# A change to a kernel

A Trainium2 kernel in raw Bass. Each change is traced through the code before it is run; then its result is given, and at the end why.

## The inputs

From the reference program:

~~~python
kernel_name = 'mk_gps_d1_gnn_r16_95bb1b'
~~~

The reference program's inputs, by name, type and shape:

~~~text
x: float32 [3125, 256]
src: int32 [100000]
dst: int32 [100000]
edge_attr_16: float32 [100000, 16]
L0_gnn_W_l: float32 [256, 256]
L0_gnn_b_l: float32 [256]
L0_gnn_W_r: float32 [256, 256]
L0_gnn_b_r: float32 [256]
L0_gnn_W_e: float32 [256, 16]
L0_gnn_att: float32 [4, 64]
L0_gnn_bias: float32 [256]
L0_mix_Wq: float32 [4, 256, 256]
L0_mix_Wk: float32 [4, 256, 256]
L0_mix_Wv: float32 [4, 256, 256]
L0_mix_Wo: float32 [4, 256, 256]
L0_mix_bo: float32 [4, 256]
L0_mix_ln1_g: float32 [4, 256]
L0_mix_ln1_b: float32 [4, 256]
L0_mix_W1: float32 [4, 256, 1024]
L0_mix_b1: float32 [4, 1024]
L0_mix_W2: float32 [4, 1024, 256]
L0_mix_b2: float32 [4, 256]
L0_mix_ln2_g: float32 [4, 256]
L0_mix_ln2_b: float32 [4, 256]
L0_ffn_Wr: float32 [256, 8]
L0_ffn_W1s: float32 [256, 1024]
L0_ffn_b1s: float32 [1024]
L0_ffn_W2s: float32 [1024, 256]
L0_ffn_b2s: float32 [256]
L0_ffn_W1p: float32 [8, 256, 1024]
L0_ffn_b1p: float32 [8, 1024]
L0_ffn_W2p: float32 [8, 1024, 256]
L0_ffn_b2p: float32 [8, 256]
~~~

## The kernel

This version passes the check below. Parts that the changes do not touch are left out, as marked.

~~~python
from contextlib import ExitStack
import numpy as np
import concourse.bass as bass
from concourse import mybir
F32 = mybir.dt.float32
I32 = mybir.dt.int32
U32 = mybir.dt.uint32
ALU = mybir.AluOpType
ACT = mybir.ActivationFunctionType
AX = mybir.AxisListType
N, D = 3125, 256
P = 125
NT = N // P
GT = 5
NG = NT // GT
# ... lines 16 to 21 left out
TE = 128
NTE = -(-E // TE)
NOWHERE = 1 << 20
WN = 112
NW = -(-N // WN)
GH = 4
HD = D // GH
GW = HD + 2
# ... lines 30 to 41 left out
ITEMS = 128 * CH
# ... lines 43 to 49 left out
WEIGH, SUM, ADD = 10, 11, 12
# ... lines 51 to 57 left out
EPS = 1e-5
# ... lines 59 to 74 left out
def layer_norm(v, s, tag, n, src, dst, st, mv, ve, rstd):
    v.sem_inc(s[tag + "_seen"], 1)
    for j in range(GT):
        v.bn_stats(st[:, j, :], src(j)).then_inc(s[tag + "_stats"], 1)
    v.wait_ge(s[tag + "_stats"], GT * n + GT)
    v.sem_inc(s[tag + "_seen"], 1)
    for j in range(GT):
        v.bn_aggr(mv[:, j, :], st[:, j, :]).then_inc(s[tag + "_aggr"], 1)
    v.wait_ge(s[tag + "_aggr"], GT * n + GT)
    v.tensor_scalar(ve[:, :], mv[:, :, 1], EPS, None, ALU.add).then_inc(s[tag + "_vareps"], 1)
    v.wait_ge(s[tag + "_rstd"], n + 1)
    for j in range(GT):
        v.tensor_scalar(dst(j), src(j), mv[:, j, 0:1], rstd[:, j:j + 1],
                        ALU.subtract, ALU.mult).then_inc(s[tag + "_out"], 1)
def rstd_side(p, s, tag, n, ve, rstd, mhalf):
    p.wait_ge(s[tag + "_vareps"], n + 1)
    p.tensor_tensor(rstd[:, :], ve[:, :], mhalf[:, :], ALU.pow).then_inc(s[tag + "_rstd"], 1)
def all_stats(v, s, tag, src, st, mv, ve, ready=None):
    for t in range(NT):
        if ready and t % GT == 0:
            ready(t // GT)
        v.bn_stats(st[:, t, :], src(t)).then_inc(s[tag + "_stats"], 1)
    v.wait_ge(s[tag + "_stats"], NT)
    for t in range(NT):
        v.bn_aggr(mv[:, t, :], st[:, t, :]).then_inc(s[tag + "_aggr"], 1)
    v.wait_ge(s[tag + "_aggr"], NT)
    v.tensor_scalar(ve[:, :], mv[:, :, 1], EPS, None, ALU.add).then_inc(s[tag + "_vareps"], 1)
    v.wait_ge(s[tag + "_rstd"], 1)
def normalised(v, s, tag, g, src, dst, mv, rstd):
    for t in range(g * GT, (g + 1) * GT):
        v.tensor_scalar(dst(t), src(t), mv[:, t, 0:1], rstd[:, t:t + 1], ALU.subtract, ALU.mult).then_inc(s[tag + "_out"], 1)
def row(x, g, j):
    return x[:, g * GT + j, :] if isinstance(g, int) else x[:, bass.ds(g * GT + j, 1), :].rearrange("p a d -> p (a d)")
def picked(a, l):
# ... lines 109 to 115 stand in the diff
        def ps(name, shape):
            return c.enter_context(nc.psum_tensor(name, shape, F32))
        KE = sb("m_ke", [P, NT, D])
        HT = sb("m_ht", [128, KC, N])
        H2 = sb("m_h2", [128, KC, GN])
        N2 = sb("m_n2", [P, GT, D])
        HID = sb("m_hid", [128, FC, GN])
        QE = sb("m_qe", [P, 2, GT, D])
        QH = HID[0:P, :, :].rearrange("p f n -> p (f n)")[:, 0:3 * GT * D].rearrange("p (g j d) -> p g j d", g=3, d=D)
        wqkv = sb("m_wqkv", [128, KC, 3 * D])
        wo = sb("m_wo", [128, KC, D])
        w1 = sb("m_w1", [128, KC, FF])
        w2 = sb("m_w2", [128, FC, D])
        ln2 = sb("m_ln2", [128, 2, KC])
        b1 = sb("m_b1", [128, FC])
        bias = sb("m_bias", [P, 2, D])
        ones = sb("m_ones", [128, 128])
        st = sb("m_st", [P, GT, 6])
        mv = sb("m_mv", [P, GT, 2])
# ... lines 135 to 144 stand in the diff
        qsum = sb("m_qsum", [P, NG, GT * MH])
        qrec = sb("m_qrec", [P, NG, GT * MH])
        KM = sb("m_kmax", [P, D])
        KG = sb("m_kgroup", [P, 2, D])
        KS = sb("m_ksum", [P, GT, D])
        KX = KS
        kcol = sb("m_kcol", [128, KC])
        kdiag = sb("m_kdiag", [128, KC, 128])
        KH = sb("m_kh", [128, KC, D])
        KB = sb("m_kb", [128, KC, D])
        CT = sb("m_ct", [128, KC, 128])
        rk = sb("m_rk", [128, KC])
        MO = sb("m_mo", [128, KC, D])
        pH = ps("m_pH", [128, 4, 512])
# ... lines 159 to 161 left out
        block = c.enter_context(nc.Block())
# ... lines 163 to 179 left out
        def _(sp):
            def load_ln1(l):
                sp.dma_start(ln1[:, 0, :], picked(w["ln1_g"], l)).then_inc(s["m_ln1_w"], 16)
                sp.dma_start(ln1[:, 1, :], picked(w["ln1_b"], l)).then_inc(s["m_ln1_w"], 16)
# ... lines 184 to 195 left out
            sp.sem_inc(s["m_ln1_w"], 32)
# ... lines 197 to 201 left out
                load_attn(l + 1)
                sp.wait_ge(s["m_o_out"], PER_O * l + PER_O + 2)
                load_ff(l + 1)
            sp.wait_ge(s["m_ksums"], DEPTH)
            sp.wait_ge(s["m_xx"], 16 * NG)
            for g in range(NG):
                tiles = slice(g * GT, (g + 1) * GT)
                sp.dma_start(KE[:, tiles, :], xx_d[:, tiles, :]).then_inc(s[f"m_whole{g}"], 16)
            for g in range(NG):
                sp.wait_ge(s[f"m_whole{g}"], 16)
        @block.gpsimd
        def _(p):
            p.memset(mhalf[:, :], -0.5).then_inc(s["m_const"], 1)
            p.memset(ones[:, :], 1.0).then_inc(s["m_const"], 1)
# ... lines 216 to 223 stand in the diff
                rows = slice(g * GN, (g + 1) * GN) if isinstance(g, int) else bass.ds(g * GN, GN)
                p.dma_start(parts[:, 0, :, :], group(x, g)).then_inc(s["m_parts"], 16)
                p.dma_start(parts[:, 1, :, :], group(xn_d, g)).then_inc(s["m_parts"], 16)
                p.dma_start(parts[:, 2, :, :], sums_d[rows, :].rearrange("(t p) d -> p t d", p=P)).then_inc(s["m_parts"], 16)
            def summed(g, n):
                p.wait_ge(s["m_parts"], 48 * n + 48)
                p.sem_inc(s["m_seen"], 1)
                p.tensor_tensor(parts[:, 0, :, :], parts[:, 0, :, :], parts[:, 1, :, :], ALU.add).then_inc(s["m_sum"], 1)
                p.wait_ge(s["m_sum"], 2 * n + 1)
                p.tensor_tensor(parts[:, 0, :, :], parts[:, 0, :, :], parts[:, 2, :, :], ALU.add).then_inc(s["m_sum"], 1)
                p.wait_ge(s["m_sum"], 2 * n + 2)
                p.sem_inc(s["m_seen"], 1)
                p.dma_start(group(xx_d, g), parts[:, 0, :, :]).then_inc(s["m_xx"], 16)
            parts_of(0)
            p.wait_ge(s["m_zero"], 1)
            p.dma_start(xg_d.rearrange("(c p) d -> p c d", p=128),
                        zero[:, :].unsqueeze(1).broadcast_to([128, xg_d.shape[0] // 128, D])).then_inc(s["m_zeroed"], 16)
            def rstd_of(n):
                rstd_side(p, s, "m_ln", n, ve, rstd, mhalf[:, 0:GT])
            def next_parts(g):
                p.wait_ge(s["m_xx"], 16 * g)
                p.sem_inc(s["m_seen"], 1)
# ... lines 246 to 280 left out
        def _(pe):
            def cols(g, j):
                return slice((g * GT + j) * P, (g * GT + j + 1) * P) if isinstance(g, int) else bass.ds((g * GT + j) * P, P)
            def transposes(n, src, ready, count, outs):
# ... lines 285 to 287 left out
                for k in range(KC):
                    for j in range(GT):
                        ins = pe.transpose(pT[:, GT * k + j, 0:P], src(j)[:, k * 128:(k + 1) * 128], ident[0:P, 0:P])
# ... lines 291 to 302 left out
            def context(l, g, first, last, q_turned):
                pe.wait_ge(s["m_kexp"], NG * l + g + 1)
                for j in range(GT):
                    f, e = first and j == 0, last and j == GT - 1
                    n_, k_ = row(KK, g, j), row(KE, g, j)
# ... lines 308 to 354 left out
            with pe.Fori(0, DEPTH) as l:
                def ln1_turned(g):
                    transposes(PER_T * l + FILL_LN1[g], lambda j: row(KK, g, j), "m_ln_out", 50 * l + LN1_DONE[g], PER_O * l)
                def q_turned(g):
                    transposes(PER_T * l + FILL_Q[g], lambda j: queries(g)[:, j, :], "m_qn", NG * l + g + 1, PER_O * l)
                def k_max_turned():
                    pe.wait_ge(s["m_kmax"], l + 1)
                    for k in range(KC):
                        ins = pe.transpose(pO0[:, k * 128:k * 128 + P], KM[:, k * 128:(k + 1) * 128], ident[0:P, 0:P])
# ... lines 364 to 408 left out
                    pe.wait_ge(s["m_o_out"], PER_O * l + m + 1)
                    pe.matmul(pO[m], CT[:, m, :], wo[:, m, :], start=True, stop=True).then_inc(s["m_o_full"], 1)
                pe.wait_ge(s["m_o_out"], PER_O * l + 4)
                attn_out(l, 0, OUT_FIRST, 0)
                attn_out(l, 1, OUT_ATTN(0), 1)
                transposes(T2(l, 0), lambda j: N2[:, j, :], "m_ln_out", 50 * l + 45, PER_O * l + OUT_ATTN(0) + GT)
                pe.wait_ge(s["m_ff_w"], 16 * FF_DMAS * l + 16 * FF_DMAS)
                for g in range(NG - 1):
                    if g:
                        attn_out(l, g + 1, OUT_ATTN(g), 1)
                    hidden(l, g)
                    transposes(T2(l, g + 1), lambda j: N2[:, j, :], "m_ln_out", 50 * l + 10 * g + 50, PER_O * l + OUT_ATTN(g) + GT)
                    mlp_out(l, g, OUT_MLP(g), 0)
                hidden(l, NG - 1)
# ... lines 423 to 428 stand in the diff
                        u = NT * n + g * GT + j
                        a.wait_ge(s["m_kq_full"], TILES * l + u + 1)
                        a.activation(queries(g)[:, j, :] if n else row(KE, g, j), pH[0:P, ROWS_OF(u), 0:D], ACT.Copy).then_inc(s["m_kq_act"], 1)
                def q_exp(g):
                    a.wait_ge(s["m_qless"], NG * l + g + 1)
                    a.activation(queries(g), queries(g), ACT.Exp, scale=QK_SCALE).then_inc(s["m_qexp"], 1)
                def k_exp(g):
                    a.wait_ge(s["m_ksub"], NG * l + g + 1)
                    kg = KE[:, g * GT:(g + 1) * GT, :]
                    a.activation(kg, kg, ACT.Exp, scale=QK_SCALE).then_inc(s["m_kexp"], 1)
                for g in range(NG):
                    rows_out(0, g, range(GT))
                rows_out(1, 0, range(GT))
                rows_out(1, 1, (0, 1, 2, 3))
# ... lines 443 to 471 left out
        def _(v):
            def norm(n, src, dst):
                layer_norm(v, s, "m_ln", n, src, dst, st, mv, ve, rstd)
# ... lines 475 to 486 left out
            def q_less(l, g):
# ... lines 488 to 490 left out
                v.tensor_tensor(by_heads(queries(g)), by_heads(queries(g)), qmax[:, :].unsqueeze(2).broadcast_to([P, GT * MH, MD]),
                                ALU.subtract).then_inc(s["m_qless"], 1)
# ... lines 493 to 513 left out
                v.wait_ge(s["m_qexp"], NG * l + g + 1)
                v.tensor_reduce(qsum[:, g, :], by_heads(queries(g)), AX.X, ALU.add).then_inc(s["m_qsum"], 1)
                v.wait_ge(s["m_qsum"], NG * l + g + 1)
                v.reciprocal(qrec[:, g, :], qsum[:, g, :]).then_inc(s["m_qrec"], 1)
            def add_rows(l, g, base, parity, which, n):
                x = XS[:, g * GT:(g + 1) * GT, :] if isinstance(g, int) else XS[:, bass.ds(g * GT, GT), :]
                v.tensor_tensor(x, x, bias[:, which, :].unsqueeze(1).broadcast_to([P, GT, D]), ALU.add).then_inc(s["m_biased"], 1)
                v.wait_ge(s["m_biased"], 2 * NG * l + n + 1)
                v.sem_inc(s["m_bias_seen"], 1)
                for j in range(GT):
                    v.wait_ge(s["m_o_full"], PER_O * l + base + j + 1)
                    x = row(XS, g, j)
                    v.tensor_tensor(x, x, pO[(j + parity) % 2][0:P, :], ALU.add).then_inc(s["m_o_out"], 1)
            def norm_after(l, g, n, base, dst):
                v.wait_ge(s["m_o_out"], PER_O * l + base + GT + 2)
# ... lines 529 to 554 stand in the diff
                    out_transposed(PER_T * l + FILL_LN1[g], group_cols(g), ln1)
                def q_out(g):
                    out_transposed(PER_T * l + FILL_Q[g], group_cols(g))
                def k_less(g):
                    if g == 0:
                        v.wait_ge(s["m_kmax_rows"], l + 1)
                        v.sem_inc(s["m_k_seen"], 1)
                    kg = KE[:, g * GT:(g + 1) * GT, :]
                    v.tensor_tensor(kg, kg, pO0[0:P, 256:512].unsqueeze(1).broadcast_to([P, GT, D]), ALU.subtract).then_inc(s["m_ksub"], 1)
                ln1_out(0)
                ln1_out(1)
                v.wait_ge(s["m_o_out"], PER_O * l + 2)
                norm(2 * NG * l, lambda j: row(XS, NG - 1, j), lambda j: row(KK, NG - 1, j))
                ln1_out(2)
                ln1_out(3)
# ... lines 570 to 579 left out
                for k in range(KC):
                    v.tensor_scalar(kdiag[:, k, :], ident[:, :], kcol[:, k:k + 1], None, ALU.mult).then_inc(s["m_kdiag"], 1)
# ... lines 582 to 602 left out
                for k in range(KC):
                    v.tensor_scalar(KB[:, k, :], pH[:, 2, 0:D], ln1[:, 1, k:k + 1], None, ALU.mult).then_inc(s["m_kb"], 1)
                v.wait_ge(s["m_moment"], l + 1)
                v.wait_ge(s["m_kb"], KC * l + KC)
                v.sem_inc(s["m_k_seen"], 1)
                for k in range(KC):
                    v.scalar_tensor_tensor(out=KH[:, k, :], in0=pH[:, k, 0:D], scalar=ln1[:, 0, k:k + 1], in1=KB[:, k, :],
# ... lines 610 to 626 left out
                def whole(g, base):
                    v.wait_ge(s["m_o_out"], PER_O * l + base + GT + 2)
                    v.wait_ge(s[f"m_whole{g}"], 16)
                    x, rest = XS[:, g * GT:(g + 1) * GT, :], KE[:, g * GT:(g + 1) * GT, :]
                    v.tensor_tensor(x, x, rest, ALU.add).then_inc(s["m_added"], 1)
                    v.wait_ge(s["m_added"], g + 1)
                def ln1_after(g):
                    if last:
                        whole(g, OUT_MLP(g))
                    norm_after(l, g, 10 * l + 2 * g + 3, OUT_MLP(g), lambda j: row(KK, g, j))
# ... lines 637 to 641 left out
                    out_transposed(T2(l, g + 1), to_h2, ln2)
                    add_rows(l, g, OUT_MLP(g), 0, 1, 2 * g + 2)
                ff_group(0, True)
                if last:
                    for g in range(1, NG - 1):
                        ff_group(g, False)
                else:
                    with v.Fori(1, NG - 1) as g:
                        ff_group(g, False)
                ln1_after(NG - 2)
                add_rows(l, NG - 1, OUT_LAST, 1, 1, 2 * NG - 1)
                if last:
                    whole(NG - 1, OUT_LAST)
                    norm(2 * NG * DEPTH, lambda j: row(XS, NG - 1, j), lambda j: row(KK, NG - 1, j))
# ... lines 656 to 662 stand in the diff
        def kept(name, shape, dt=F32):
            return keep.enter_context(nc.sbuf_tensor(name, shape, dt))
        XRW = kept("g_xr", [128, NW, GD])
        SRCX = kept("g_srcx", [TE, ITEMS], I32)
        DLX = kept("g_dlx", [TE, ITEMS])
        WP = kept("g_wp", [1, ITEMS // IG], I32)
        attx = kept("g_attx", [128, GD])
        we = kept("g_we", [ED, GD])
        bias = kept("g_bias", [WN, D])
        with ExitStack() as c:
            XL = c.enter_context(nc.sbuf_tensor("p_xl", [WN, NW, GD], F32))
            XT = c.enter_context(nc.sbuf_tensor("p_xt", [128, KC, NW * WN], F32))
            wlr = c.enter_context(nc.sbuf_tensor("p_wlr", [128, KC, 2, GD], F32))
            blr = c.enter_context(nc.sbuf_tensor("p_blr", [WN, 2, GD], F32))
            attb = c.enter_context(nc.sbuf_tensor("p_attb", [128, D], F32))
            st = c.enter_context(nc.sbuf_tensor("p_st", [P, NT, 6], F32))
            mv = c.enter_context(nc.sbuf_tensor("p_mv", [P, NT, 2], F32))
# ... lines 680 to 685 stand in the diff
                return c.enter_context(nc.sbuf_tensor(name, shape, dt))
            ends_i = sb("i_ends_i", [NW, 2, NTE], I32)
            below = sb("i_below", [NW, 2, NTE])
            wbase = sb("i_wbase", [NW, 2])
            counts = sb("i_counts", [NW, 2])
            nitems = sb("i_nitems", [NW, 1])
            evens = sb("i_evens", [NW, NTE // 2 + 1])
            wide = sb("i_wide", [NW, 2, 128])
            one28 = sb("i_one28", [NW, 128])
            upto = sb("i_upto", [NW, NW])
            inum = sb("i_inum", [128, CH])
            lane = sb("i_lane", [128, NW])
            tab = sb("i_tab", [128, 3, NW])
            shift = sb("i_shift", [128, NW])
# ... lines 700 to 724 left out
            pN = c.enter_context(nc.psum_tensor("i_pN", [128, 512], F32))
            pX = [pT[0:TE, 4 * n, :] for n in range(2)]
            block = c.enter_context(nc.Block())
            @block.sync
            def _(sp):
                def x_group(q):
                    sp.dma_start(XS[:, q * GT:(q + 1) * GT, :], x[:, q * GT:(q + 1) * GT, :]).then_inc(s[f"p_x{q}"], 16)
# ... lines 732 to 776 left out
            def _(a):
                def x_group(q):
                    a.dma_start(XS[:, q * GT:(q + 1) * GT, :], x[:, q * GT:(q + 1) * GT, :]).then_inc(s[f"p_x{q}"], 16)
# ... lines 780 to 785 left out
                for q in range(NG):
                    a.wait_ge(s["p_t_full"], q + 1)
                    for k in range(KC):
                        ins = a.activation(XT[:, k, q * GN:(q + 1) * GN].rearrange("p (j n) -> p j n", j=GT), pT[:, GT * k:GT * k + GT, 0:P], ACT.Copy)
                    ins.then_inc(s["p_t_out"], 1)
                    a.wait_ge(s["p_ln_out"], GT * q + GT)
                    a.dma_start(xn_d[:, q * GT:(q + 1) * GT, :], XS[:, q * GT:(q + 1) * GT, :]).then_inc(s["p_xn_d"], 16)
                    for w in range(READY[q], READY[q + 1]):
                        a.wait_ge(s["p_lr"], w + 1)
                        a.activation(XL[:, w, :], pP[0:WN, w % 4, 0:GD], ACT.Copy).then_inc(s["p_xl"], 1)
                a.wait_ge(s["i_ea"], 32)
                a.dma_start(eat_d[0:128, :], eaT[:, :]).then_inc(s["i_ea_out"], 16)
                a.dma_start(ea_d[0:128, :], ea[:, :]).then_inc(s["i_ea_out"], 16)
                for n in range(CH):
                    a.wait_ge(s["i_x"], CH + n + 1)
                    a.activation(DLX[:, n * 128:(n + 1) * 128], pX[(CH + n) % 2], ACT.Copy).then_inc(s["i_dl_out"], 1)
                a.wait_ge(s["i_ea_out"], 32)
                a.wait_ge(s["p_xn_d"], 16 * NG)
            @block.gpsimd
# ... lines 805 to 811 stand in the diff
                p.iota(lane[:, :], pattern=[[1, NW]], base=0, channel_multiplier=0, allow_small_or_imprecise_dtypes=True).then_inc(s["i_const"], 1)
                p.memset(edge[:, :], -1.0).then_inc(s["i_const"], 1)
                p.memset(one28[:, :], 1.0).then_inc(s["i_const"], 1)
                p.memset(beyond[:, :], NTE).then_inc(s["i_const"], 1)
                p.wait_ge(s["i_const"], 7)
                p.affine_select(out=upto[:, :], in_=one28[:, 0:NW], compare_op=ALU.is_ge, fill=0.0, base=0,
                                pattern=[[1, NW]], channel_multiplier=-1).then_inc(s["i_upto"], 1)
                def rstd_of(q):
                    p.wait_ge(s["p_ln_vareps"], q + 1)
                    p.tensor_tensor(rstd[:, q * GT:(q + 1) * GT], ve[:, q * GT:(q + 1) * GT], mhalf[:, 0:GT], ALU.pow).then_inc(s["p_ln_rstd"], 1)
                for q in range(3):
                    rstd_of(q)
                p.wait_ge(s["i_tile"], 1)
                for k in range(CH):
                    at = bass.IndirectOffsetOnAxis(ap=tile_i[:, k:k + 1], axis=0)
                    p.indirect_dma_start(out=src_i[:, k, :], out_offset=None, in_=g["src"], in_offset=at).then_inc(s["i_src" if k else "i_src0"], 16)
                    p.indirect_dma_start(out=dst_i[:, k, :], out_offset=None, in_=g["dst"], in_offset=at).then_inc(s["i_dst"], 16)
                    if k == 0:
# ... lines 830 to 835 stand in the diff
                p.wait_ge(s["i_x_out"], 1)
                p.wait_ge(s["p_t_full"], NG)
                p.wait_ge(s["p_xn_d"], 16 * NG)
                p.wait_ge(s["p_xl_d"], 16 * (NW // XW))
                for n in range(IG * EARLY):
                    p.indirect_dma_start(out=zone[:, n * GD:(n + 1) * GD], out_offset=None, in_=xl_d,
                                         in_offset=bass.IndirectOffsetOnAxis(ap=SRCX[:, n:n + 1], axis=0)).then_inc(s["g_early"], 16)
                p.wait_ge(s["g_early"], 16 * IG * EARLY)
            @block.tensor
            def _(pe):
                def window(n, w):
                    for k in range(KC):
                        ins = pe.matmul(pP[0:WN, w % 4, 0:GD], XT[:, k, w * WN:(w + 1) * WN], wlr[:, k, n, :], start=(k == 0), stop=(k == KC - 1))
                    ins.then_inc(s["p_lr"], 1)
                def index_turned(n):
# ... lines 851 to 855 left out
                    elif n == CH:
                        pe.wait_ge(s["i_dl"], 1)
                    if 2 <= n < CH + 2:
                        pe.wait_ge(s["i_x_out"], n - 1)
                    elif n >= CH + 2:
                        pe.wait_ge(s["i_dl_out"], n - CH - 1)
                    pe.transpose(pX[n % 2], (src_f if n < CH else dl)[:, n % CH, :], ident[:, :]).then_inc(s["i_x"], 1)
                for q in range(NG):
                    pe.wait_ge(s["p_ln_out"], GT * (q + 1))
                    if q:
                        pe.wait_ge(s["p_t_out"], q)
                    for k in range(KC):
                        for j in range(GT):
                            ins = pe.transpose(pT[:, GT * k + j, 0:P], XS[:, GT * q + j, k * 128:(k + 1) * 128], ident[0:P, 0:P])
                    ins.then_inc(s["p_t_full"], 1)
# ... lines 871 to 877 stand in the diff
                            pe.wait_ge(s["p_xl"], w - 3)
                        window(0, w)
                    if q == 0:
                        pe.wait_ge(s["i_wide"], 2)
                        pe.wait_ge(s["i_upto"], 1)
                        pe.matmul(pN[:, 0:NW], wide[:, 0, :], upto[:, :], start=True, stop=True)
                        pe.matmul(pN[:, NW:2 * NW], wide[:, 0, :], ident[0:NW, 0:NW], start=True, stop=True)
                        pe.matmul(pN[:, 2 * NW:3 * NW], wide[:, 1, :], ident[0:NW, 0:NW], start=True, stop=True).then_inc(s["i_tab"], 1)
                    elif q == 1:
                        pe.wait_ge(s["i_pair"], 2)
                        pe.transpose(pN[0:2 * CH, 128:256], pair[:, :, :].rearrange("p n c -> p (n c)"), ident[:, :]).then_inc(s["i_pair_turned"], 1)
                index_turned(0)
                for w in range(NW):
                    if w < 4:
# ... lines 892 to 897 left out
                    if w == ANY_TURN:
                        pe.wait_ge(s["i_any"], 2)
                        pe.transpose(pN[0:2 * CH, 0:128], anyb[:, :, :].rearrange("p n c -> p (n c)"), ident[:, :]).then_inc(s["i_any_turned"], 1)
            @block.vector
            def _(v):
# ... lines 903 to 914 left out
                def x_stats(q):
                    v.wait_ge(s[f"p_x{q}"], 16)
                    for t in range(q * GT, (q + 1) * GT):
                        v.bn_stats(st[:, t, :], XS[:, t, :]).then_inc(s["p_ln_stats"], 1)
                    v.wait_ge(s["p_ln_stats"], GT * q + GT)
                    for t in range(q * GT, (q + 1) * GT):
                        v.bn_aggr(mv[:, t, :], st[:, t, :]).then_inc(s["p_ln_aggr"], 1)
                    v.wait_ge(s["p_ln_aggr"], GT * q + GT)
                    v.tensor_scalar(ve[:, q * GT:(q + 1) * GT], mv[:, q * GT:(q + 1) * GT, 1], EPS, None, ALU.add).then_inc(s["p_ln_vareps"], 1)
                def x_norm(q):
                    v.wait_ge(s["p_ln_rstd"], q + 1)
                    normalised(v, s, "p_ln", q, lambda t: XS[:, t, :], lambda t: XS[:, t, :], mv, rstd)
# ... lines 927 to 937 left out
                then(v.tensor_tensor(nitems[:, :], counts[:, 0:1], counts[:, 1:2], ALU.subtract))
# ... lines 939 to 946 left out
                then(v.tensor_tensor(shift[:, :], tab[:, 2, :], tab[:, 0, :], ALU.subtract))
# ... lines 948 to 992 left out
                def between(w):
# ... lines 994 to 999 left out
                    elif w == 3:
                        v.wait_ge(s["i_next"], 1)
                        v.wait_ge(s["i_base"], 1)
                        v.tensor_tensor(dl[:, :, :], dst_f[:, :, :], base[:, :].unsqueeze(2).broadcast_to([128, CH, TE]), ALU.subtract).then_inc(s["i_dl"], 1)
# ... lines 1004 to 1033 left out
        with ExitStack() as mid:
            ACC = mid.enter_context(nc.sbuf_tensor("g_acc", [WN, NW, MW], F32))
            with ExitStack() as c:
                def sb(name, shape, dt=F32):
                    return c.enter_context(nc.sbuf_tensor(name, shape, dt))
# ... lines 1039 to 1056 left out
                OH = sb("b_oh", [TE, 2, IG, WN])
# ... lines 1058 to 1061 left out
                pS = c.enter_context(nc.psum_tensor("a_pS", [128, IG, 512], F32))
                pM = c.enter_context(nc.psum_tensor("b_pM", [128, 2, 512], F32))
                pA = c.enter_context(nc.psum_tensor("c_pA", [128, 512], F32))
                pY = c.enter_context(nc.psum_tensor("c_pY", [128, 512], F32))
                block = c.enter_context(nc.Block())
                TILES_AT, GATHER_AT, STORE_AT = 0, 2, 5
                def by_item(row):
                    return row.rearrange("p (h i) -> p h i", h=GH)
                def gathered(k):
                    if k < ZSLOTS:
                        return zone[:, k * IG * GD:(k + 1) * IG * GD].rearrange("p (i d) -> p i d", i=IG)
# ... lines 1073 to 1163 left out
                def _(p):
                    p.iota(node[:, :], pattern=[[0, 1]], base=0, channel_multiplier=1, allow_small_or_imprecise_dtypes=True).then_inc(s["a_const"], 1)
                    p.iota(nodes[:, :], pattern=[[1, WN]], base=0, channel_multiplier=0, allow_small_or_imprecise_dtypes=True).then_inc(s["a_const"], 1)
                    def slot(i, base, t):
                        if t == GATHER_AT:
                            p.wait_ge(s["s_tiles"], 16 * i + 16)
                            wait(p, "s_staged", 32 * i, 0)
                            p.sem_inc(s["a_seen"], 1)
# ... lines 1172 to 1174 left out
                        if t % BSTEPS == 0:
                            p.wait_ge(s[f"a_ix{t // BSTEPS}"], 16 * i + 16)
                            p.sem_inc(s["a_seen"], 1)
# ... lines 1178 to 1180 left out
                        p.sem_inc(s["a_seen"], 1)
                        for j in range(IG):
                            n = IG * (t % BSTEPS) + j
                            if j % 2 == 0:
                                wait(p, f"a_scored{j // 2}", base, t + 1 - AHEAD)
                                p.sem_inc(s["a_seen"], 1)
# ... lines 1187 to 1190 left out
                def _(pe):
                    def slot(i, base, t):
# ... lines 1193 to 1196 left out
                        def scores(h, ws):
                            wait(pe, f"a_gated{h}", base, t)
                            for j in (2 * h, 2 * h + 1):
                                o = pS[0:TE, j, 0:GD]
                                pe.matmul(o, lt[:, j, :], XRW[:, bass.ds(ws[h], 1), :].rearrange("p a d -> p (a d)"), start=True, stop=False)
                                ins = pe.matmul(o, ident[:, :], gathered(t)[:, j, :], start=False, stop=True)
# ... lines 1203 to 1218 left out
                        if tau == 0:
                            wait(pe, "a_alpha", base, t)
                            pe.transpose(pA[0:CP, 0:TE], AX_[:, par, :, :].rearrange("p h i -> p (h i)"), ident[:, :]).then_inc(s["c_turned"], 1)
                        elif tau == 3:
                            pe.wait_ge(s["c_p"], n)
                            pe.wait_ge(s["c_cl"], n)
                            for d in range(2):
                                ins = pe.transpose(pY[0:TE, 256 + d * CP:256 + (d + 1) * CP], PC[:, d, :], ident[0:CP, 0:CP])
# ... lines 1227 to 1242 left out
                        if tau == 0:
# ... lines 1244 to 1246 left out
                            eye = by_item(ident[0:CP, 0:CP])[:, :, 0:BI]
# ... lines 1248 to 1253 left out
                        if tau == 2:
                            pe.wait_ge(s["c_diff"], n)
                            pe.matmul(pA[0:1, 0:GH], FB[:, 0, 0:1], by_item(ident[0:CP, 0:CP])[:, :, 0], start=True, stop=True).then_inc(s["c_new"], 1)
                        elif tau == 4:
                            pe.wait_ge(s["c_fade"], n)
                            row = OH[0:1, (t - SUM) % 2, 0, :]
                            pe.matmul(pA[0:WN, 0:GH], row, fade[:, :], start=True, stop=False)
                            pe.matmul(pA[0:WN, 0:GH], row, minus[:, :], start=False, stop=True).then_inc(s["c_scale"], 1)
# ... lines 1262 to 1265 left out
                def _(a):
                    def slot(i, base, t):
                        tau, odd, n = chain_of(i, t)
                        par = 1 if odd else 0
                        if tau == 3:
                            a.wait_ge(s["c_back"], n)
                            a.activation(PCX[:, par, :, :, :].rearrange("p i h d -> p d h i"),
                                         pY[0:TE, 256:256 + 2 * CP].rearrange("p (d h i) -> p d h i", d=2, h=GH)[:, :, :, 0:BI], ACT.Copy).then_inc(s["c_pcx"], 1)
# ... lines 1274 to 1277 left out
                        if exists(base, t, -WEIGH):
# ... lines 1279 to 1282 left out
                            a.activation(m[:, :, 0:GD].rearrange("p i (h d) -> p i h d", h=GH)[:, :, :, HD:GW], of[:, first:first + IG, :, :], ACT.Copy)
                            for j in range(IG if exists(base, t, 0) else IG // 2):
                                for h in range(GH):
                                    part = slice(h * GW, h * GW + HD)
                                    ins = a.activation(m[:, j, part], gathered(ts)[:, j, part], ACT.Copy, scale=of[:, first + j, h, 0:1])
# ... lines 1288 to 1294 left out
                def _(v):
# ... lines 1296 to 1311 left out
                    def slot(i, base, t):
# ... lines 1313 to 1359 left out
                        elif tau == 2:
                            v.wait_ge(s["c_max"], n)
                            v.tensor_tensor(FB[:, 1, :], scores, FB[:, 0, :], ALU.subtract).then_inc(s["c_diff"], 1)
                        elif tau == 3:
                            v.wait_ge(s["c_new"], n)
                            v.tensor_tensor(fade[:, :], by_item(ST[0:1, 1 - par, 0, 0:CP])[:, :, BI], pA[0:1, 0:GH], ALU.subtract).then_inc(s["c_step"], 1)
# ... lines 1366 to 1379 left out
                        if tau == 1:
# ... lines 1381 to 1383 left out
                            v.sem_inc(s["c_seen"], 1)
# ... lines 1385 to 1409 left out
            with ExitStack() as c:
                def sb(name, shape, dt=F32):
                    return c.enter_context(nc.sbuf_tensor(name, shape, dt))
# ... lines 1413 to 1424 left out
                pL = c.enter_context(nc.psum_tensor("e_pL", [128, 2, 512], F32))
                pE = c.enter_context(nc.psum_tensor("e_pE", [128, 6, 512], F32))
# ... lines 1427 to 1430 left out
                block = c.enter_context(nc.Block())
# ... lines 1432 to 1435 left out
                def _(sp):
# ... lines 1437 to 1439 left out
                    for k, v1 in enumerate(ln1_of):
                        sp.dma_start(ln1[:, k, :], v1).then_inc(s["e_ln1"], 16)
                    for q in range(NG):
                        sp.dma_start(XS[:, q * GT:(q + 1) * GT, :], xn_d[:, q * GT:(q + 1) * GT, :]).then_inc(s["e_xs"], 16)
                    for n in range(4):
                        at = slice(n * QUARTER, (n + 1) * QUARTER)
                        sp.wait_ge(s["e_silu"], n + 1)
                        sp.dma_start(sums_d.rearrange("(w p) d -> p w d", p=WN)[:, at, :], S[:, at, :]).then_inc(s["e_stored"], 16)
# ... lines 1448 to 1451 left out
                def _(pe):
                    def turned(n):
                        if n >= 2:
                            pe.wait_ge(s["e_laT"], n - 1)
                        for i in range(LW):
                            ins = pe.transpose(pL[:, n % 2, i * WN:(i + 1) * WN], la[:, LW * n + i, :], ident[0:WN, 0:WN])
                        ins.then_inc(s["e_lt"], 1)
                    def sums(n):
# ... lines 1460 to 1463 left out
                        for i in range(EW):
# ... lines 1465 to 1467 left out
                            ins = pe.matmul(o, ident[0:WN, 0:WN], XL[:, w, :], start=False, stop=True)
# ... lines 1469 to 1478 left out
                def _(a):
                    a.activation(la[:, :, 0:WN], ident[0:WN, 0:WN].unsqueeze(1).broadcast_to([WN, NW, WN]), ACT.Copy).then_inc(s["e_eye"], 1)
                    for n in range(NW // LW):
                        a.wait_ge(s["e_lt"], n + 1)
                        a.activation(laT[:, n * LW * WN:(n + 1) * LW * WN], pL[:, n % 2, 0:LW * WN], ACT.Copy).then_inc(s["e_laT"], 1)
                    for n in range(2):
# ... lines 1485 to 1488 left out
                        for w in range(n * HALF, (n + 1) * HALF):
                            for h in range(GH):
                                part = slice(h * GW, h * GW + HD)
                                ins = a.activation(EO[:, w, part], XL[:, w, part], ACT.Copy, scale=e12[:, 1, w, h:h + 1])
# ... lines 1493 to 1499 left out
                def _(v):
# ... lines 1501 to 1519 left out
                    def gates(n):
# ... lines 1521 to 1523 left out
                        v.tensor_tensor(e12[:, 0, at, :], cmax[:, at, :], m[:, at, :], ALU.subtract)
                        v.tensor_tensor(e12[:, 1, at, :], own[:, at, :], m[:, at, :], ALU.subtract).then_inc(s["e_less"], 1)
# ... lines 1526 to 1559 left out
HB = BS // 2
HALF_BLOCKS = (2 * N + EXPERTS * (HB - 1)) // HB
# ... lines 1562 to 1568 left out
def experts(nc, s, XS, NR, ident, w, out, xg_d, y_d):
    with ExitStack() as c:
        def sb(name, shape, dt=F32):
            return c.enter_context(nc.sbuf_tensor(name, shape, dt))
        def ps(name, shape):
            return c.enter_context(nc.psum_tensor(name, shape, F32))
# ... lines 1575 to 1606 left out
        before = room[:, :].rearrange("p (b e) -> p b e", e=EXPERTS)
# ... lines 1608 to 1628 left out
        block = c.enter_context(nc.Block())
# ... lines 1630 to 1646 left out
        def _(sp):
# ... lines 1648 to 1650 left out
            def free(G):
                sp.wait_ge(s["f_gelu"], FC * G - FC + 4)
                sp.sem_inc(s["f_seen"], 1)
            def load_b2(b, h):
                e = sp.value_load(table[0:1, 0, (slice(b, b + 1) if isinstance(b, int) else bass.ds(b, 1))], min_val=0, max_val=EXPERTS - 1)
                sp.wait_ge(s["f_drained"], 2 * (FIRST + b))
                sp.sem_inc(s["f_seen"], 1)
# ... lines 1658 to 1680 left out
            for g in range(NG):
                sp.wait_ge(s["f_done"], 2 * GT * (g + 1))
                sp.dma_start(rows[:, g * GT:(g + 1) * GT, :], XS[:, g * GT:(g + 1) * GT, :]).then_inc(s["f_stored"], 16)
            sp.wait_ge(s["f_stored"], 16 * NG)
        @block.gpsimd
        def _(p):
# ... lines 1687 to 1702 left out
            for t in range(NT):
                for k in range(2):
                    p.indirect_dma_start(out=xg_d, out_offset=bass.IndirectOffsetOnAxis(ap=posi[:, k, t:t + 1], axis=0),
# ... lines 1706 to 1715 left out
            def fetch(b, h):
                p.wait_ge(s["f_xgt"], b + 1)
                p.dma_start(tiles(XG, b, h), at(xg_d, b)).then_inc(s[f"f_xg{h}"], 16)
# ... lines 1719 to 1739 left out
        def _(pe):
# ... lines 1741 to 1748 left out
            for g in range(NG):
                if g:
                    pe.wait_ge(s["f_t_out"], g)
                for k in range(KC):
                    for j in range(GT):
                        ins = pe.transpose(pL[:, GT * k + j, 0:P], NR[:, GT * g + j, k * 128:(k + 1) * 128], ident[0:P, 0:P])
# ... lines 1755 to 1791 left out
            def turn(b, h):
                pe.wait_ge(s["f_xgt"], b + 1)
                pe.wait_ge(s[f"f_xg{h}"], (8 * b + 16) if h == 0 else (8 * b + 8))
                for k in range(KC):
                    for r in range(1 if single(b) else 2):
                        ins = pe.transpose(pT[:, h, (2 * k + r) * 128:(2 * k + r + 1) * 128],
                                           XG[:, h, r, k * 128:(k + 1) * 128], ident[:, :])
# ... lines 1799 to 1853 left out
        def _(v):
# ... lines 1855 to 1859 left out
            v.sem_inc(s["f_gelu"], 4)
            v.sem_inc(s["f_drained"], 2)
            v.sem_inc(s["f_xgt"], 2)
# ... lines 1863 to 1874 left out
            v.tensor_tensor(rw[:, :, :], logits, spread(rmax[:, :]), ALU.subtract).then_inc(s["f_lsub"], 1)
# ... lines 1876 to 1906 left out
            v.tensor_tensor(rank[:, :, :], upto[:, :, :], tot[:, :, :], ALU.subtract)
            v.tensor_scalar(limit[:, :], nb[:, 1, :], float(BS), None, ALU.mult)
            v.tensor_tensor(odd[:, :], nb[:, 0, :], nb[:, 1, :], ALU.subtract)
# ... lines 1910 to 1912 left out
            v.tensor_tensor(base[:, :], nbi[:, :], nb[:, 1, :], ALU.subtract)
# ... lines 1914 to 1916 left out
            then(v.tensor_tensor(jump[:, :], oddi[:, :], odd[:, :], ALU.subtract))
# ... lines 1918 to 1922 left out
            then(v.tensor_tensor(jump[:, :], jump[:, :], limit[:, :], ALU.subtract))
# ... lines 1924 to 1932 left out
            v.tensor_scalar(left[:, :], jnum[:, :], spill[:, 0:1], None, ALU.subtract)
# ... lines 1934 to 1938 left out
            then(v.tensor_tensor(eo[:, :], eo[:, :], eb[:, 0, PAIRS:BLOCKS], ALU.subtract))
# ... lines 1940 to 1945 left out
            then(v.tensor_tensor(XS[:, :, :], XS[:, :, :], b2s[:, :].unsqueeze(1).broadcast_to([P, NT, D]), ALU.add))
# ... lines 1947 to 1954 left out
            def unit_rows(u):
                G = unit_step(u)
                for j, t in enumerate(tiles_of(u)):
                    v.wait_ge(s["f_rows"], 2 * G + j + 1)
                    v.tensor_tensor(XS[:, t, :], XS[:, t, :], pO[0:P, j, 0:D], ALU.add).then_inc(s["f_drained"], 1)
# ... lines 1960 to 1984 left out
            def combine(g):
                v.wait_ge(s[f"f_mine{g}"], 32 * GT)
                for k, rows in enumerate((NR, Y1)):
                    for t in range(g * GT, (g + 1) * GT):
                        v.scalar_tensor_tensor(out=XS[:, t, :], in0=rows[:, t, :], scalar=gate[:, k, t:t + 1], in1=XS[:, t, :],
# ... lines 1990 to 1998 left out
def gps_layer(nc, a, out):
    with ExitStack() as c:
        zone = c.enter_context(nc.sbuf_tensor("XS", [128, NT * D], F32))
        XS = zone[0:P, :].rearrange("p (t d) -> p t d", d=D)
        ident = c.enter_context(nc.sbuf_tensor("ident", [128, 128], F32))
        dram = lambda n, shape, dt=F32: nc.dram_tensor(n, shape, dt).ap()
        xn_d, xx_d = dram("xn_d", (P, NT, D)), dram("xx_d", (P, NT, D))
        sums_d = dram("sums_d", (NW * WN, D))
        scratch = {"key": dram("key_d", (ITEMS * TE + 2,)), "dl": dram("dl_d", (ITEMS, TE)),
                   "eat": dram("eat_d", (STAGED, ED * TE)), "ea": dram("ea_d", (STAGED, ED * TE)), "tl": dram("tl_d", (STAGED,), I32),
                   "xl": dram("xl_d", (NW * WN, GD)), "wl": dram("wl_d", (ITEMS,), I32),
                   "breaks": dram("breaks_d", (ITEMS, 2 * TE)), "any": dram("any_d", (2, ITEMS))}
        xg_d, y_d = dram("xg_d", (HALF_BLOCKS * HB, D)), dram("y_d", (HALF_BLOCKS * HB, D))
        s = Names(nc)
        with nc.Block() as block:
            @block.gpsimd
            def _(p):
                p.memset(ident[:, :], 0.0).then_inc(s["const"], 1)
                p.wait_ge(s["const"], 1)
                p.affine_select(out=ident[:, :], in_=ident[:, :], compare_op=ALU.not_equal, fill=1.0, base=0,
                                pattern=[[-1, 128]], channel_multiplier=1).then_inc(s["const"], 1)
                p.wait_ge(s["const"], 2)
        part = lambda prefix: {n[len(prefix):]: v for n, v in a.items() if n.startswith(prefix)}
# ... lines 2022 to 2032 stand in the diff
        s.give_back()
def laid_out(inputs):
    a = {n: np.asarray(v) for n, v in inputs.items()}
    tiles = NTE + 1
    spare = tiles * TE - E
    ea = np.pad(a["edge_attr_16"], ((0, spare), (0, 0))).reshape(tiles, TE, ED)
    src = np.pad(a["src"], (0, spare)).reshape(tiles, TE)
    dst = np.pad(a["dst"], (0, spare), constant_values=NOWHERE).reshape(tiles, TE)
    d = {"x": a["x"].reshape(NT, P, D).transpose(1, 0, 2), "gnn_src": src, "gnn_dst": dst, "gnn_dstT": dst.T, "gnn_ea": ea.reshape(tiles, -1),
         "gnn_eaT": ea.transpose(0, 2, 1).reshape(tiles, -1)}
    d["gnn_W_eT"] = a["L0_gnn_W_e"].T
    for n in ("att", "bias"):
        d[f"gnn_{n}"] = a[f"L0_gnn_{n}"]
    def wide(v):
# ... lines 2047 to 2053 left out
    for n in ("Wq", "Wk", "Wv", "Wo", "bo", "W1", "W2", "b2"):
        d[f"mix_{n}"] = a[f"L0_mix_{n}"]
    for n in ("ln1_g", "ln1_b", "b1", "ln2_g", "ln2_b"):
        d[f"mix_{n}"] = columns(a[f"L0_mix_{n}"])
# ... lines 2058 to 2073 left out
~~~

## The check

Each version is built for the chip and then run in the instruction-level simulator with its race detector on. The run must end, and the outputs must be finite and agree with the reference within bounds. A version can fail by a data race, a semaphore race, a deadlock, NaN or inf, wrong values, a read of memory that it has not written, or a refusal by the build. The simulator fills memory that was never written with NaN and refuses most reads of bytes that still belong to an earlier tile.

## Change 1, to the kernel above

~~~diff
--- before.py
+++ after.py
@@ -109,7 +109,7 @@
     if isinstance(l, int):
         return a[l]
     return a[bass.ds(l, 1)].rearrange("a b c -> (a b) c" if len(a.shape) == 3 else "a b -> (a b)")
-def mixer(nc, s, XS, KK, ident, w, xg_d, x, xn_d, sums_d, xx_d, ln1):
+def mixer(nc, s, XS, KK, ident, w, xg_d, x, xn_d, sums_d, xx_d, ln1, scale0):
     with ExitStack() as c:
         def sb(name, shape, dt=F32):
             return c.enter_context(nc.sbuf_tensor(name, shape, dt))
@@ -135,10 +135,6 @@
         ve = sb("m_ve", [P, GT])
         rstd = sb("m_rstd", [P, GT])
         mhalf = sb("m_mhalf", [P, NT])
-        st0 = sb("m_st0", [P, NG - 1, GT, 6])
-        mv0 = sb("m_mv0", [P, NG - 1, GT, 2])
-        ve0 = sb("m_ve0", [P, NG - 1, GT])
-        rstd0 = sb("m_rstd0", [P, NG - 1, GT])
         zero = sb("m_zero", [128, D])
         parts = sb("m_parts", [P, 3, GT, D])
         qmax = sb("m_qmax", [P, GT * MH])
@@ -216,8 +212,6 @@
             p.memset(CT[:, :, :], 0.0).then_inc(s["m_const"], 1)
             p.memset(zero[:, :], 0.0).then_inc(s["m_zero"], 1)
             p.wait_ge(s["m_const"], 3)
-            for g in range(NG - 1):
-                rstd_side(p, s, "m_ln0", g, ve0[:, g, :], rstd0[:, g, :], mhalf[:, 0:GT])
             def group(a, g):
                 return a[:, g * GT:(g + 1) * GT, :] if isinstance(g, int) else a[:, bass.ds(g * GT, GT), :]
             def parts_of(g):
@@ -423,6 +417,8 @@
                 mlp_out(l, NG - 1, OUT_LAST, 1)
         @block.scalar
         def _(a):
+            for t in range(2 * GT, 4 * GT):
+                a.activation(KK[:, t, :], XS[:, t, :], ACT.Copy, scale=scale0[:, t:t + 1]).then_inc(s["m_first_out"], 1)
             with a.Fori(0, DEPTH) as l:
                 def rows_out(n, g, tiles):
                     for j in tiles:
@@ -529,26 +525,17 @@
                 norm(n, lambda j: row(XS, g, j), dst)
             for name, k in (("m_t_out", 1), ("m_o_out", 2), ("m_gelu", 2)):
                 v.sem_inc(s[name], k)
-            def first_stats(g):
-                for j in range(GT):
-                    v.bn_stats(st0[:, g, j, :], XS[:, g * GT + j, :]).then_inc(s["m_ln0_stats"], 1)
-                v.wait_ge(s["m_ln0_stats"], GT * g + GT)
-                for j in range(GT):
-                    v.bn_aggr(mv0[:, g, j, :], st0[:, g, j, :]).then_inc(s["m_ln0_aggr"], 1)
-                v.wait_ge(s["m_ln0_aggr"], GT * g + GT)
-                v.tensor_scalar(ve0[:, g, :], mv0[:, g, :, 1], EPS, None, ALU.add).then_inc(s["m_ln0_vareps"], 1)
-            def first_norm(g):
-                v.wait_ge(s["m_ln0_rstd"], g + 1)
+            for g in range(2):
                 if g:
                     v.sem_inc(s["m_ln_out"], GT)
                 for j in range(GT):
-                    v.tensor_scalar(row(KK, g, j), XS[:, g * GT + j, :], mv0[:, g, j, 0:1], rstd0[:, g, j:j + 1],
-                                    ALU.subtract, ALU.mult).then_inc(s["m_ln_out"], 1)
-            first_stats(0)
-            for g in range(1, NG - 1):
-                first_stats(g)
-                first_norm(g - 1)
-            first_norm(NG - 2)
+                    t = g * GT + j
+                    v.tensor_scalar(KK[:, t, :], XS[:, t, :], scale0[:, t:t + 1], None, ALU.mult).then_inc(s["m_ln_out"], 1)
+            v.wait_ge(s["m_ln_out"], 3 * GT)
+            v.wait_ge(s["m_first_out"], GT)
+            v.sem_inc(s["m_ln_out"], 2 * GT)
+            v.wait_ge(s["m_first_out"], 2 * GT)
+            v.sem_inc(s["m_ln_out"], 2 * GT)
             def layer(l, last):
                 v.wait_ge(s["m_ln1_w"], 32 * l + 32)
                 def ln1_out(g):
@@ -656,7 +643,7 @@
             with v.Fori(0, DEPTH - 1) as l:
                 layer(l, False)
             layer(DEPTH - 1, True)
-def graph_attention(nc, s, zone, XS, ident, x, xn_d, g, sums_d, scratch, ln1, ln1_of):
+def graph_attention(nc, s, zone, XS, ident, x, xn_d, g, sums_d, scratch, ln1, ln1_of, scale0):
     key_d, dl_d, eat_d, ea_d, xl_d, wl_d, tl_d, breaks_d, any_d = (scratch[n] for n in ("key", "dl", "eat", "ea", "xl", "wl", "tl", "breaks", "any"))
     by_head = lambda a: a.rearrange("p (h d) -> p h d", h=GH)
     with ExitStack() as keep:
@@ -680,6 +667,7 @@
             ve = c.enter_context(nc.sbuf_tensor("p_ve", [P, NT], F32))
             rstd = c.enter_context(nc.sbuf_tensor("p_rstd", [P, NT], F32))
             mhalf = c.enter_context(nc.sbuf_tensor("p_mhalf", [P, NT], F32))
+            eps0 = c.enter_context(nc.sbuf_tensor("p_eps0", [P, NT], F32))
             pT = c.enter_context(nc.psum_tensor("p_pT", [128, 12, 128], F32))
             pP = c.enter_context(nc.psum_tensor("p_pP", [128, 4, 512], F32))
             def sb(name, shape, dt=F32):
@@ -805,7 +793,8 @@
             def _(p):
                 p.memset(mhalf[:, :], -0.5).then_inc(s["p_const"], 1)
                 p.memset(XT[:, :, N:], 0.0).then_inc(s["p_const"], 1)
-                p.wait_ge(s["p_const"], 2)
+                p.memset(eps0[:, :], EPS).then_inc(s["p_const"], 1)
+                p.wait_ge(s["p_const"], 3)
                 p.iota(wbase[:, :], pattern=[[WN, 2]], base=0, channel_multiplier=WN, allow_small_or_imprecise_dtypes=True).then_inc(s["i_const"], 1)
                 p.iota(evens[:, :], pattern=[[2, NTE // 2 + 1]], base=0, channel_multiplier=0, allow_small_or_imprecise_dtypes=True).then_inc(s["i_const"], 1)
                 p.iota(inum[:, :], pattern=[[128, CH]], base=0, channel_multiplier=1, allow_small_or_imprecise_dtypes=True).then_inc(s["i_const"], 1)
@@ -830,6 +819,15 @@
                         rstd_of(3)
                     elif k == 2:
                         rstd_of(4)
+                p.wait_ge(s["p_ln_rstd"], NG)
+                for n in range(2):
+                    if n:
+                        p.wait_ge(s["p_scale0"], n)
+                    p.tensor_tensor(scale0[:, :], scale0[:, :] if n else mv[:, :, 1], rstd[:, :], ALU.mult).then_inc(s["p_scale0"], 1)
+                p.wait_ge(s["p_scale0"], 2)
+                p.tensor_tensor(scale0[:, :], scale0[:, :], eps0[:, :], ALU.add).then_inc(s["p_scale0"], 1)
+                p.wait_ge(s["p_scale0"], 3)
+                p.tensor_tensor(scale0[:, :], scale0[:, :], mhalf[:, :], ALU.pow).then_inc(s["p_scale0"], 1)
                 at = bass.IndirectOffsetOnAxis(ap=tile_i[:, 0:1], axis=0)
                 p.indirect_dma_start(out=eaT[:, :], out_offset=None, in_=g["eaT"], in_offset=at).then_inc(s["i_ea"], 16)
                 p.indirect_dma_start(out=ea[:, :], out_offset=None, in_=g["ea"], in_offset=at).then_inc(s["i_ea"], 16)
@@ -871,7 +869,7 @@
                     if q == 0:
                         pe.wait_ge(s["p_linear"], 1)
                     elif q == NG - 1:
-                        pe.wait_ge(s["p_const"], 2)
+                        pe.wait_ge(s["p_const"], 3)
                     pe.wait_ge(s["p_t_out"], q + 1)
                     for w in range(READY[q], READY[q + 1]):
                         if w >= 4:
@@ -2022,11 +2020,12 @@
         s.give_back()
         s = Names(nc)
         ln1 = c.enter_context(nc.sbuf_tensor("m_ln1", [128, 2, KC], F32))
-        graph_attention(nc, s, zone, XS, ident, a["x"], xn_d, part("gnn_"), sums_d, scratch, ln1, (a["mix_ln1_g"][0], a["mix_ln1_b"][0]))
+        scale0 = c.enter_context(nc.sbuf_tensor("m_scale0", [P, NT], F32))
+        graph_attention(nc, s, zone, XS, ident, a["x"], xn_d, part("gnn_"), sums_d, scratch, ln1, (a["mix_ln1_g"][0], a["mix_ln1_b"][0]), scale0)
         s.give_back()
         normed = c.enter_context(nc.sbuf_tensor("normed", [P, NT, D], F32))
         s = Names(nc)
-        mixer(nc, s, XS, normed, ident, part("mix_"), xg_d, a["x"], xn_d, sums_d, xx_d, ln1)
+        mixer(nc, s, XS, normed, ident, part("mix_"), xg_d, a["x"], xn_d, sums_d, xx_d, ln1, scale0)
         s.give_back()
         s = Names(nc)
         experts(nc, s, XS, normed, ident, part("ffn_"), out, xg_d, y_d)
~~~

### Trace

**Step 1. The diff, hunk by hunk.**
- `mixer` gains the argument `scale0`.
- `st0`, `mv0`, `ve0` and `rstd0` are removed from the mixer's SBUF.
- The mixer's gpsimd loses the loop over `rstd_side(... "m_ln0" ...)`.
- The mixer's scalar engine gains ten activations over tiles 10 to 19, from `XS` to `KK`, each with `m_first_out` +1.
- The mixer's vector engine loses `first_stats` and `first_norm`. It gains ten `tensor_scalar` over tiles 0 to 9, and waits on `m_ln_out` and `m_first_out` around two `sem_inc`.
- `graph_attention` gains `scale0` and a tile `eps0` [125, 25].
- The preparation gpsimd gains a third `p_const` memset and a wait of 3.
- The same queue gains four `tensor_tensor` into `scale0`, each with `p_scale0` +1.
- The PE wait on `p_const` goes from 2 to 3.
- `gps_layer` allocates `m_scale0` [125, 25] and passes it on.

**Step 2. Is the arithmetic right?** `XS` is reloaded from `xn_d`, which holds (x − mean)·rstd. Its mean is near 0 and its variance is var·rstd². The four operations give var·rstd, var·rstd², that plus EPS, then the power −0.5. This is the second norm's rstd, so a multiply alone replaces subtract and multiply. The values agree within rounding.

**Step 3. Are `mv` and `rstd` complete when gpsimd reads them?** `rstd_of(q)` waits for `p_ln_vareps` q+1, and that vector op follows `v.wait_ge(s["p_ln_aggr"], GT * q + GT)`. All five groups have therefore been aggregated. `rstd_of(4)` is issued at k == 2, and `p.wait_ge(s["p_ln_rstd"], NG)` needs 5 increments, which the five calls supply. Each takes a slice of the [125, 25] tile. The reads are covered.

**Step 4. The in-place chain on `scale0`.** n=0 writes and raises the count to 1. n=1 waits for 1 and raises it to 2. The add waits for 2, the pow for 3, and the count ends at 4. `eps0` and `mhalf` are ready by `p.wait_ge(s["p_const"], 3)`. All operands are SBUF fp32 of shape [125, 25], and `mv[:, :, 1]` is a step within the partition. `pow` on this engine is already in `rstd_side`. The chain is ordered.

**Step 5. Does the pow reach the mixer?** No printed wait takes `p_scale0` to 4. The reader is in a later `nc.Block()`. The mixer's last `norm` likewise leaves `KK` writes unawaited at the block's end, and `experts` reads them as `NR`. How a block closes is not printed. This remains a small risk.

**Step 6. `p_const` and `i_const`.** The PE wait at q == NG − 1 moves to 3, which covers the memset of `XT[:, :, N:]`. Other waits on `p_const` may stand in left-out lines. `i_const` still has seven increments: wbase, evens, inum, lane, edge, one28, beyond. The counts agree.

**Step 7. The scalar activations.** Tiles t = 10 to 19 read `XS[:, t, :]` and `scale0[:, t:t+1]`, and they write `KK[:, t, :]`. A [P,1] scale with Copy is legal on ScalarE. The first vector write of `XS` comes in the layer, after `v.wait_ge(s["m_first_out"], 2 * GT)`. The write-after-read is closed there.

**Step 8. The count of `m_ln_out`.** Old: 5, 15, 25, 35 for groups 0 to 3. New: g=0 gives 5. g=1 gives `sem_inc` 5 plus five ops, so 15. Then come +10 for 25 and +10 for 35. The layer's first norm takes it to 40 and the next to 45, matching `50 * l + 45`. Working back from `ln1_after`, n=3 ends at 55 and n=5 at 65, so PE's thresholds for groups 0 and 1 at l=0 are 5 and 15. `LN1_DONE` itself is left out. The totals agree and nothing deadlocks.

**Step 9. Can a threshold be met before its writes?** For the tail, `v.wait_ge(s["m_ln_out"], 3 * GT)` precedes the first `sem_inc` of 10. Threshold 15 is therefore reached only after group 1 has landed. Threshold 25 follows `m_first_out` 5, and 35 follows 10. Those are sound.

For g=1 the queue runs five `tensor_scalar` on tiles 0 to 4, then at once `v.sem_inc(s["m_ln_out"], GT)`. No wait stands between them. The Trainium skill's PSUM page says that a sequencer instruction waits only for earlier ones to be dispatched, so its increment is no completion signal. The semaphore can then go from 0 to 5 by the `sem_inc` alone, or from 2 to 7 with tiles 2, 3 and 4 unwritten. PE's first `transposes` waits for exactly 5 and then reads `row(KK, 0, j)` for j = 0 to 4.

**Step 10. What guarded this before?** After `first_norm(0)` came `first_stats(2)`. Its `v.wait_ge(s["m_ln0_stats"], 15)` is met by vector ops queued behind group 0's norm, and only then came group 1's `sem_inc`. `first_stats(3)` did the same for group 1. The removed block carried those waits away. One old gap remains in the passing code: `first_norm(3)` raises the count after `first_norm(2)` with only `m_ln0_rstd` in between, which does not cover group 2's writes. PE reaches threshold 25 after two groups of transposes, so the gap could stay hidden there. It also means a checker may order `sem_inc` behind the queue. In the new code PE waits at threshold 5 before any transposes, so no earlier group can hide the gap there.

**Step 11. Space.** The mixer loses 800 bytes per partition and gains 100. Preparation gains 200, and the attention and expert phases gain 100. The totals cannot be formed from the printed lines.

**Step 12. Weighing.** Values, shapes and counts hold. The one real fault is the `sem_inc` between groups 0 and 1. The wait for 5 on `m_ln_out` can be met by the sequencer's increment in place of group 0's completions. The consequence is a PE read of `KK` that races the vector writes. The semaphore ambiguity is met first, at the wait itself. The counterweight is the similar unguarded increment in the passing code. The forecast is a semaphore race, held with moderate confidence.

Verdict before the run: it fails with a semaphore race (chance of passing: 46 in 100).

### Result

The version failed with a semaphore race.

~~~text
SemaphoreRace: PE (I-13367) waits for semaphore $124 m_ln_out >= 5, which can be met by DVE (I-8080) (incremented it to 1), DVE (I-8081) (incremented it to 2), DVE (I-8082) (incremented it to 3), DVE (I-8083) (incremented it to 4), DVE (I-8084) (incremented it to 5) and also by DVE (I-8080) (incremented it to 1), DVE (I-8081) (incremented it to 2), DVE (I-8082) (incremented it to 3), DVE (I-8083) (incremented it to 4), DVE (I-8084) (incremented it to 5), DVE (I-8085) (incremented it to 10), DVE (I-8086) (incremented it to 11), DVE (I-8087) (incremented it to 12), DVE (I-8088) (incremented it to 13), DVE (I-8089) (incremented it to 14): on hardware the wait may pass after either.
~~~

## Trying a fix

Step 9 found this fault. I-8080 to I-8084 are group 0's five multiplies; I-8085 is `v.sem_inc(s["m_ln_out"], GT)`, 5 to 10 in the message. PE I-13367 waits for 5. The vector queue must wait for those five completions before that increment.

~~~diff
--- before.py
+++ after.py
@@ -528,4 +528,5 @@
             for g in range(2):
                 if g:
+                    v.wait_ge(s["m_ln_out"], GT)
                     v.sem_inc(s["m_ln_out"], GT)
                 for j in range(GT):
~~~

The new wait needs 5, which group 0 supplies, so it cannot deadlock, and every later increment is ordered after the five that PE counts. The totals stay 5, 15, 25 and 35. The two later `sem_inc` already stand behind waits. What could still show is `m_first_out` >= 5 with ten activations in one queue, if their completions count as unordered, or the handover of `scale0` between blocks. Both look sound, so a pass is likely. Chance of passing: 86 in 100.

The patched version passed the check.

The run confirms that with the added wait the check reports no race on `m_ln_out`, and that nothing it reports lay hidden behind the first fault; the patched version was not run on a chip. The patch cures the fault and keeps the whole change. The Vector queue now holds group 1's multiplies until group 0's five have completed. The printed lines of the change show no second place to mend.

## Why change 1 failed

The rule is stated in the Trainium skill's PSUM page: the sequencer waits only for earlier instructions to be dispatched, so its increment signals no completion. An increment that a wait did not count is safe when it is ordered after the wait or after the increments counted; the bare one was ordered after neither.

Before the change, the waits in `first_stats(2)` stood in front of it, met by Vector operations queued behind group 0's norm. By the skill's rule a chip would be exposed too: PE may transpose `KK` tiles not yet written. How often is not run.

The trace in hindsight. The forecast was right. Steps 9 and 10 decided it, and both hold on this point. The result answers step 10's doubt that a checker "may order `sem_inc` behind the queue" only for this increment: here the checker reported it. The old gap that step 10 names, `first_norm(3)` raising the count right after `first_norm(2)`, stood in the kernel before the change, which passed the check, and nothing shown says why it was not reported. It is absent from the patched version, where both late increments follow waits on `m_first_out`. Step 5 leaves the end of a block open and steps 6 and 11 leave unseen lines open; the patched version keeps those parts and passes. Step 8 derives thresholds 5 and 15 although `LN1_DONE` is left out; the message confirms the 5.

To carry over. When a removed block held waits between an engine's completion increments and a later bare `sem_inc` on the same semaphore, check whether some wait or an explicit drain still proves the earlier operations complete before that `sem_inc`, or whether the `sem_inc` is ordered after the other engine's wait that counts them, above all if that engine's threshold equals their count.
